# A change to a kernel

A Trainium2 kernel in Tile for eight cores. Each change is traced through the code before it is run; then its result is given, and at the end why.

## The inputs

From the reference program:

~~~python
kernel_name = 'mk_prb_d2_jaxref_r8_d37282'
~~~

The reference program's inputs, by name, type and shape, before any split over the cores:

~~~text
L0_attn_x: bfloat16 [2, 512, 256]
L0_attn_wq_idx: bfloat16 [256, 2048]
L0_attn_wk_idx: bfloat16 [256, 128]
L0_attn_w_iw: bfloat16 [256, 16]
L0_attn_wq: bfloat16 [256, 2048]
L0_attn_wk: bfloat16 [256, 128]
L0_attn_wv: bfloat16 [256, 128]
L0_attn_wo: bfloat16 [2048, 256]
L0_ffn_w_router: bfloat16 [256, 8]
L0_ffn_w_gate: bfloat16 [8, 256, 512]
L0_ffn_w_up: bfloat16 [8, 256, 512]
L0_ffn_w_down: bfloat16 [8, 512, 256]
L1_attn_A_log: bfloat16 [256, 16]
L1_attn_D_skip: bfloat16 [256]
L1_attn_W_x: bfloat16 [256, 96]
L1_attn_W_dt: bfloat16 [64, 256]
L1_attn_b_dt: bfloat16 [256]
L1_ffn_w_gate: bfloat16 [256, 1024]
L1_ffn_w_up: bfloat16 [256, 1024]
L1_ffn_w_down: bfloat16 [1024, 256]
~~~

## The kernel

This version passes the check below.

~~~python
import numpy as np
import ml_dtypes
import concourse.bass as bass
import concourse.tile as tile
from concourse import mybir
F32 = mybir.dt.float32
BF = mybir.dt.bfloat16
H16 = mybir.dt.float16
ALU = mybir.AluOpType
ACTF = mybir.ActivationFunctionType
GRP = [list(range(8))]
NEG = -1.0e30
def input_shard_spec():
    return {
        "L0_attn_x": ("core_a", None, None),
        "L1_attn_A_log": (("core_b", "hbm"), None),
        "L1_attn_W_dt": (None, ("core_b", "hbm")),
        "L1_attn_b_dt": (("core_b", "hbm"),),
    }
def _tables():
    p = np.arange(128)
    eye = np.eye(128, dtype=np.float32)
    cbf = np.concatenate([eye, NEG * eye], 1).astype(ml_dtypes.bfloat16)
    sumsel = (p[:, None] // 16 == np.arange(8)[None]).astype(np.float32)
    fold = (p[:, None] % 32 == np.arange(32)[None]).astype(np.float32)
    c16 = np.concatenate([eye, sumsel, fold], 1).astype(np.float16)
    grp = (p[:, None] // 32 == np.arange(4)[None]).astype(np.float32)
    eye = np.concatenate([eye, np.tile(fold, (1, 4)), grp], 1)
    j, r, i = np.meshgrid(np.arange(4), np.arange(4), np.arange(32), indexing="ij")
    key = (128 * j + 4 * i + r).reshape(-1)
    mask = np.stack([(key[None] > (4 * p + rr)[:, None]) for rr in range(4)]).astype(ml_dtypes.bfloat16)
    par = np.stack([np.broadcast_to(np.arange(2) == r % 2, (128, 2)) for r in range(4)]).astype(ml_dtypes.bfloat16)
    mask = np.concatenate([mask, par], 2)
    before = (p[:, None] < p[None]).astype(np.float32)
    slots = np.broadcast_to(np.arange(1, 65, dtype=np.float32), (128, 64))
    disp = np.concatenate([before, slots], 1).astype(np.float16)
    ids = np.zeros((4, 128, 2, 2, 128), np.float16)
    for dg in range(4):
        for c in range(64):
            d = 64 * dg + c
            for th in range(2):
                ids[dg, d % 128, th, d // 128, 64 * th + c] = 1.0
    return cbf, c16, eye, mask, ids.reshape(4, 128, 512), disp
def kernel(tc, ins, outs):
    nc = tc.nc
    out = outs[0]
    v, s, g, t_, sy = nc.vector, nc.scalar, nc.gpsimd, nc.tensor, nc.sync
    cbf_d, c16_d, eye_d, mask_d, ids_d, disp_d = [nc.inline_tensor(a, name=f"tab{i}") for i, a in enumerate(_tables())]
    from contextlib import ExitStack, nullcontext
    with ExitStack() as st:
        W = st.enter_context(tc.sbuf_pool(name="w", bufs=1))
        A = st.enter_context(tc.sbuf_pool(name="a", bufs=1))
        R = st.enter_context(tc.sbuf_pool(name="rot", bufs=4))
        PS = st.enter_context(tc.psum_pool(name="ps", bufs=3))
        PM = st.enter_context(tc.psum_pool(name="pm", bufs=3))
        PA = st.enter_context(tc.psum_pool(name="pa", bufs=1))
        E = mybir.EngineType
        st.enter_context(tc.manual_schedule(engines={E.PE, E.Activation, E.DVE, E.SP}))
        chain = [None]
        nc_engines = mybir.ALL_ENGINES
        def pool(f):
            if chain[0] is None:
                chain[0] = f().ins
            else:
                with tc.issue_after(chain[0]):
                    r = f()
                chain[0] = r.ins
            return chain[0]
        def share(dst, src, stream, **pat):
            with tc.issue_after(chain[0]) if chain[0] is not None else nullcontext():
                with tc.collective(replica_groups=GRP, shared_outs=[dst], sems=1, stream=stream) as cc:
                    (sem,) = cc.sems
                    inc = cc.remote_dma_broadcast_einops(dst, src, remote_sem=sem, **pat)
                    chain[0] = [i for i in nc.cur_bb.bb.instructions[-40:] if isinstance(i, mybir.InstRemoteDMABroadcastHostgenTriggerAnt)][-1]
                    cc.wait_inc(sem, inc, acquire=[dst])
        def ps(name, shape=(128, 512), dt=F32):
            return PS.tile(list(shape), dt, name=name, tag="mm")
        def pm(name, shape=(128, 512), dt=F32):
            return PM.tile(list(shape), dt, name=name, tag="mo")
        def mm(o, l, r, start, stop, **k):
            return t_.matmul(o, lhsT=l, rhs=r, start=start, stop=stop, **k)
        def kpn(nm):
            return ins[nm][:, :].rearrange("(k p) n -> p k n", p=128)
        xball = W.tile([128, 4, 256], BF, name="xball")
        xsrc = ins["L0_attn_x"][0].rearrange("(p r) d -> p r d", r=4)
        sy.dma_start(out=xball[:, 0:2], in_=xsrc[:, 0:2])
        s.dma_start(out=xball[:, 2:4], in_=xsrc[:, 2:4])
        s.preload_act_table_set("natural_log_exp_and_others")
        r_v = v.snap(v.partition_id() % 4)
        eye32 = W.tile([128, 260], F32, name="eye32")
        s.dma_start(out=eye32[:], in_=eye_d[:, :])
        c16 = W.tile([128, 168], H16, name="c16")
        sy.dma_start(out=c16[:], in_=c16_d[:, :])
        wsm = W.tile([128, 2, 24], BF, name="wsm")
        s.dma_start(out=wsm[:, :, 0:16], in_=kpn("L0_attn_w_iw"))
        s.dma_start(out=wsm[:, :, 16:24], in_=kpn("L0_ffn_w_router"))
        wqi = W.tile([128, 2, 2048], BF, name="wqi")
        wkk = W.tile([128, 2, 384], BF, name="wkk")
        for q in range(4):
            sy.dma_start(out=wqi[:, :, q * 512:(q + 1) * 512], in_=kpn("L0_attn_wq_idx")[:, :, q * 512:(q + 1) * 512])
            if q == 1:
                sy.dma_start(out=wkk[:, :, 0:128], in_=kpn("L0_attn_wk_idx"))
        cbf = W.tile([128, 256], BF, name="cbf")
        sy.dma_start(out=cbf[:], in_=cbf_d[:, :])
        p_s = sy.snap(sy.partition_id())
        r_s = p_s % 4
        disp = W.tile([128, 192], H16, name="disp")
        sy.dma_start(out=disp[:], in_=disp_d[:, :])
        c01p = W.tile([128, 514], BF, name="c01")
        c01 = c01p[:, 0:512]
        sy.dma_start(out=c01p[:], in_=mask_d[bass.ds(r_s, 1), :, :].squeeze(0))
        ident16 = c16[:, 0:128]
        identbf = cbf[:, 0:128]
        negid = cbf[:, 128:256]
        wxr = W.tile([128, 2, 2, 8, 16], BF, name="wxr")
        wxT = W.tile([64, 2, 128], BF, name="wxT")
        eps = W.tile([128, 1], F32, name="eps")
        zt = W.tile([128, 512], H16, name="zt")
        v.memset(zt[:], 0.0)
        v.memset(eps[:], 1e-5)
        ones = W.tile([128, 1], F32, name="ones")
        v.memset(ones[:], 1.0)
        def warm(n):
            o = ps("warm")
            for _ in range(n):
                mm(o[:], zt[:, 0:128], zt[:], True, True)
        warm(8)
        b4_t = t_.snap((t_.partition_id() // 4) * 4)
        pT = A.tile([128, 4, 4, 16, 32], BF, name="pT")
        vaug = A.tile([128, 4, 129], BF, name="vaug")
        wz = W.tile([128, 2, 2, 128], H16, name="wz")
        dmat = A.tile([128, 2, 256], H16, name="dmat")
        diag = A.tile([128, 4, 640], H16, name="diag")
        v.memset(diag[:], 0.0)
        def stats(src, mv):
            st6 = R.tile([128, 6], F32, name="st6", tag="st6")
            v.bn_stats(out=st6[:], in_=src)
            v.bn_aggr(out=mv, in_=st6[:])
        def rstd(var, n, nm):
            rs = R.tile([128, n], F32, name=nm + "r", tag=f"rs{n}")
            ve = R.tile([128, n], F32, name=nm + "e", tag=f"ve{n}")
            s.activation(ve[:], var, ACTF.Ln, bias=eps[:])
            s.activation(rs[:], ve[:], ACTF.Exp, scale=-0.5)
            return rs
        def norm(dst, src, mean, rs):
            v.tensor_scalar(out=dst, in0=src, scalar1=mean, scalar2=rs, op0=ALU.subtract, op1=ALU.mult)
        xo = A.tile([128, 256], BF, name="xo")
        v.tensor_copy(xo[:], xball[:, bass.ds(r_v, 1), :].squeeze(1))
        mv1 = A.tile([128, 2], F32, name="mv1")
        stats(xo[:], mv1[:])
        rs1 = rstd(mv1[:, 1:2], 1, "ln1")
        mvb = A.tile([128, 4, 2], F32, name="mvb")
        rsb = []
        xn32 = A.tile([128, 256], F32, name="xn32")
        for q in range(2):
            for r in (2 * q, 2 * q + 1):
                stats(xball[:, r, :], mvb[:, r, :])
            if q == 0:
                rsb.append(rstd(mvb[:, 0:2, 1], 2, "lnb0"))
                norm(xn32[:], xo[:], mv1[:, 0:1], rs1[:])
        w32 = W.tile([128, 2, 24], F32, name="w32")
        v.tensor_copy(w32[:], wsm[:])
        tp = ps("tp", (128, 2, 128))
        for k in range(2):
            t_.transpose(tp[:, k, :], xn32[:, k * 128:(k + 1) * 128], eye32[:, 0:128])
        xnT = A.tile([128, 2, 128], H16, name="xnT")
        s.copy(out=xnT[:], in_=tp[:])
        xnT32 = A.tile([128, 2, 128], F32, name="xnT32")
        s.copy(out=xnT32[:], in_=tp[:])
        rsb.append(rstd(mvb[:, 2:4, 1], 2, "lnb1"))
        xnb = A.tile([128, 4, 256], H16, name="xnb")
        for r in range(4):
            norm(xnb[:, r, :], xball[:, r, :], mvb[:, r, 0:1], rsb[r // 2][:, r % 2:r % 2 + 1])
        def proj_mm(wt, q, nm, pool=None):
            o = (pool or ps)(nm)
            for hh in range(4):
                h = 4 * q + hh
                for k in range(2):
                    mm(o[:, hh * 128:(hh + 1) * 128], wt[:, k, h * 128:(h + 1) * 128], xnT[:, k, :], k == 0, k == 1)
            return o
        def evac(eng, dst, src):
            if eng == "s":
                s.copy(out=dst, in_=src)
            else:
                v.tensor_copy(dst, src)
        qiT = A.tile([128, 2048], H16, name="qiT")
        kiT = A.tile([128, 512], H16, name="kiT")
        def qi(q, eng):
            o = proj_mm(wqi, q, "qi", pm if q > 0 else ps)
            evac(
                eng,
                qiT[:, q * 512:(q + 1) * 512].rearrange("p (g h t) -> p g h t", g=4, h=4),
                o[:].rearrange("p (h g t) -> p g h t", h=4, g=4),
            )
        qi(0, "s")
        qi(1, "s")
        lg = PA.tile([128, 24], F32, name="lg", tag="pa0")
        for k in range(2):
            mm(lg[:], xnT32[:, k, :], w32[:, k, :], k == 0, k == 1)
        o2 = proj_mm(wqi, 2, "qi", pm)
        iw = A.tile([128, 24], F32, name="iw")
        v.tensor_copy(iw[:], lg[:])
        rw = A.tile([128, 16, 4], F32, name="rw")
        v.tensor_tensor(
            out=rw[:],
            in0=iw[:, 0:16].unsqueeze(2).broadcast_to([128, 16, 4]),
            in1=eye32[:, 256:260].unsqueeze(1).broadcast_to([128, 16, 4]),
            op=ALU.mult,
        )
        xb = A.tile([128, 2, 512], H16, name="xb")
        for k in range(2):
            tq = ps("tq", (128, 4, 128), H16)
            for r in range(4):
                t_.transpose(tq[:, r, :], xnb[:, r, k * 128:(k + 1) * 128], ident16)
            dst = xb[:, k, :].rearrange("p (j r i) -> p r j i", j=4, r=4)
            src = tq[:].rearrange("p r (j i) -> p r j i", j=4)
            if k == 0:
                s.copy(out=dst, in_=src)
            else:
                v.tensor_copy(dst, src)
        evac("s", qiT[:, 1024:1536].rearrange("p (g h t) -> p g h t", g=4, h=4), o2[:].rearrange("p (h g t) -> p g h t", h=4, g=4))
        o3 = proj_mm(wqi, 3, "qi", pm)
        pw = PA.tile([128, 4, 4, 4], F32, name="pw", tag="pa1")
        mm(pw[:].rearrange("p q h g -> p (q h g)"), eye32[:, 128:256], rw[:].rearrange("p h g -> p (h g)"), True, True)
        pwm = A.tile([128, 4, 4, 4], F32, name="pwm")
        v.tensor_tensor(
            out=pwm[:].rearrange("p q h g -> p q g h"),
            in0=pw[:].rearrange("p q h g -> p q g h"),
            in1=eye32[:, 256:260].unsqueeze(1).unsqueeze(1).broadcast_to([128, 4, 4, 4]),
            op=ALU.mult,
        )
        iwp = A.tile([128, 4, 4], F32, name="iwp")
        v.tensor_reduce(out=iwp[:], in_=pwm[:].rearrange("p q h g -> p q g h"), axis=mybir.AxisListType.X, op=ALU.add)
        o = ps("ki")
        for k in range(2):
            mm(o[:], wkk[:, k, 0:128], xb[:, k, :], k == 0, k == 1)
        s.copy(out=kiT[:], in_=o[:])
        evac("s", qiT[:, 1536:2048].rearrange("p (g h t) -> p g h t", g=4, h=4), o3[:].rearrange("p (h g t) -> p g h t", h=4, g=4))
        exd = W.tile([128, 16, 8, 16], H16, name="exd")
        pool(lambda: g.tensor_copy(exd[:], ident16.rearrange("p (i d) -> p i d", d=8).unsqueeze(3).broadcast_to([128, 16, 8, 16])))
        wq = W.tile([128, 2, 2048], BF, name="wq")
        for q, nm in ((1, "L0_attn_wk"), (2, "L0_attn_wv")):
            sy.dma_start(out=wkk[:, :, q * 128:(q + 1) * 128], in_=kpn(nm))
        for q in range(4):
            sy.dma_start(out=wq[:, :, q * 512:(q + 1) * 512], in_=kpn("L0_attn_wq")[:, :, q * 512:(q + 1) * 512])
        wge = W.tile([128, 2, 512], BF, name="wge")
        sy.dma_start(out=wge[:], in_=ins["L0_ffn_w_gate"][bass.ds(p_s, 1), :, :].squeeze(0).rearrange("(k p) n -> p k n", p=128))
        wue = W.tile([128, 2, 512], BF, name="wue")
        sy.dma_start(out=wue[:], in_=ins["L0_ffn_w_up"][bass.ds(p_s, 1), :, :].squeeze(0).rearrange("(k p) n -> p k n", p=128))
        wde = W.tile([128, 4, 256], BF, name="wde")
        wo = W.tile([128, 16, 256], BF, name="wo")
        for q in range(4):
            pool(lambda: g.tensor_tensor(
                out=diag[:, q].rearrange("p (g c) -> p g c", g=4)[:, :, 0:32],
                in0=c16[:, 136:168].unsqueeze(1).broadcast_to([128, 4, 32]),
                in1=iwp[:, q].unsqueeze(2).broadcast_to([128, 4, 32]),
                op=ALU.mult,
            ))
        pool(lambda: g.memset(vaug[:, :, 128:129], 1.0))
        pool(lambda: g.memset(wz[:], 0.0))
        rt = iw[:, 16:24]
        mx = A.tile([128, 8], F32, name="mx")
        v.max(out=mx[:], in_=rt)
        ex = A.tile([128, 8], F32, name="ex")
        nmx = A.tile([128, 1], F32, name="nmx")
        v.tensor_scalar(out=nmx[:], in0=mx[:, 0:1], scalar1=-1.0, scalar2=None, op0=ALU.mult)
        s.activation(ex[:], rt, ACTF.Exp, bias=nmx[:])
        sel = A.tile([128, 8], H16, name="sel")
        v.tensor_scalar(out=sel[:], in0=rt, scalar1=mx[:, 1:2], scalar2=None, op0=ALU.is_ge)
        rk = PA.tile([128, 8], F32, name="rk", tag="pa1")
        mm(rk[:], disp[:, 0:128], sel[:], True, True)
        rkm = A.tile([128, 8], H16, name="rkm")
        v.scalar_tensor_tensor(out=rkm[:], in0=rk[:], scalar=1.0, in1=sel[:], op0=ALU.add, op1=ALU.mult)
        P = A.tile([128, 8, 64], H16, name="P")
        v.tensor_tensor(
            out=P[:],
            in0=disp[:, 128:192].unsqueeze(1).broadcast_to([128, 8, 64]),
            in1=rkm[:].unsqueeze(2).broadcast_to([128, 8, 64]),
            op=ALU.is_equal,
        )
        xn16 = A.tile([128, 256], H16, name="xn16")
        pool(lambda: g.tensor_copy(xn16[:], xn32[:]))
        xdT = A.tile([128, 8, 2, 64], H16, name="xdT")
        xall = A.tile([128, 8, 128], H16, name="xall")
        def dispatch(k):
            o = pm("xd")
            mm(o[:], xn16[:, k * 128:(k + 1) * 128], P[:].rearrange("p e s -> p (e s)"), True, True)
            s.copy(out=xdT[:, :, k, :], in_=o[:].rearrange("p (e s) -> p e s", e=8))
        kT = A.tile([128, 512], H16, name="kT")
        qT = A.tile([128, 2048], H16, name="qT")
        hT = A.tile([128, 4, 512], BF, name="hT")
        o = ps("v")
        for j in range(4):
            for k in range(2):
                mm(o[:, j * 128:(j + 1) * 128], xb[:, k, j * 128:(j + 1) * 128], wkk[:, k, 256:384], k == 0, k == 1)
        v.tensor_copy(vaug[:, :, 0:128], o[:].rearrange("p (j d) -> p j d", j=4))
        def qp(q, eng):
            o = proj_mm(wq, q, "q")
            evac(eng, qT[:, q * 512:(q + 1) * 512], o[:])
        ips = PA.tile([128, 512], F32, name="ips", tag="pa0")
        rls = {}
        banks = []
        for q in (0, 2):
            banks += [[(q, 3)], [(q, 0), (q, 2)], [(q, 1), (q + 1, 1)], [(q + 1, 0), (q + 1, 2)], [(q + 1, 3)]]
        def L(b):
            o = ps("L")
            off = 0
            for q, gt in banks[b]:
                n = 128 * gt + 128
                mm(o[:, off:off + n], qiT[:, (4 * q + gt) * 128:(4 * q + gt + 1) * 128], kiT[:, 0:n], True, True)
                off += n
            rl = R.tile([128, 512], H16, name="rl", tag="rl")
            if b % 2 == 0:
                s.activation(rl[:], o[:], ACTF.Relu)
            else:
                v.tensor_scalar(out=rl[:], in0=o[:], scalar1=0.0, scalar2=None, op0=ALU.max)
            rls[b] = rl
        L(0)
        L(1)
        L(2)
        mm(ips[:], negid, c01, True, False)
        for b in range(10):
            off = 0
            for q, gt in banks[b]:
                n = 128 * gt + 128
                mm(ips[:, 0:n], diag[:, q, 128 * gt:128 * gt + 128], rls[b][:, off:off + n], False, b == 9)
                off += n
            if b + 3 < 10:
                L(b + 3)
            if b == 1:
                comb = A.tile([128, 8], F32, name="comb")
                csum = A.tile([128, 1], F32, name="csum")
                crec = A.tile([128, 1], F32, name="crec")
                v.scalar_tensor_tensor(out=comb[:], in0=rt, scalar=mx[:, 1:2], in1=ex[:], op0=ALU.is_ge, op1=ALU.mult)
                v.tensor_reduce(out=csum[:], in_=comb[:], axis=mybir.AxisListType.X, op=ALU.add)
                v.reciprocal(out=crec[:], in_=csum[:])
                v.tensor_scalar(out=comb[:], in0=comb[:], scalar1=crec[:], scalar2=None, op0=ALU.mult)
                cw = A.tile([128, 2, 8], F32, name="cw")
                v.tensor_tensor(
                    out=cw[:],
                    in0=comb[:].unsqueeze(1).broadcast_to([128, 2, 8]),
                    in1=c01p[:, 512:514].unsqueeze(2).broadcast_to([128, 2, 8]),
                    op=ALU.mult,
                )
                dispatch(0)
            if b == 2:
                dispatch(1)
                share(xall[:], xdT[:].rearrange("p e k s -> p e (k s)"), "g1", rearrange="R p S f -> S p R f")
                Pc = A.tile([128, 8, 2, 64], BF, name="Pc")
                for h in range(2):
                    pool(lambda: g.tensor_tensor(out=Pc[:, :, h, :], in0=P[:], in1=cw[:, h, :].unsqueeze(2).broadcast_to([128, 8, 64]), op=ALU.mult))
                s.copy(out=wde[0:1, 0, 0:1], in_=xdT[0:1, 0, 1, 0:1])
                sy.dma_start(out=wde[:], in_=ins["L0_ffn_w_down"][bass.ds(p_s, 1), :, :].squeeze(0).rearrange("(k p) n -> p k n", p=128))
                for q in range(2):
                    sy.dma_start(out=wo[:, 8 * q:8 * q + 8, :], in_=ins["L0_attn_wo"][1024 * q:1024 * q + 1024, :].rearrange("(h p) n -> p h n", p=128))
                wx = W.tile([128, 2, 96], BF, name="wx")
                sy.dma_start(out=wx[:], in_=kpn("L1_attn_W_x"))
                wdt = W.tile([64, 64], BF, name="wdt")
                sy.dma_start(out=wdt[:], in_=ins["L1_attn_W_dt"][:, :])
                bdt = W.tile([128, 1], BF, name="bdt")
                for q in range(2):
                    sy.dma_start(out=bdt[q * 64:(q + 1) * 64, :], in_=ins["L1_attn_b_dt"][:].unsqueeze(1))
                alog = W.tile([128, 8], BF, name="alog")
                dsk = W.tile([128, 2], BF, name="dsk")
                with nc.allow_non_contiguous_dma(reason="tiny tables"):
                    sy.dma_start(out=alog[:], in_=ins["L1_attn_A_log"][:, :].rearrange("(i d) n -> (d n) i", i=8))
                    sy.dma_start(out=dsk[:], in_=ins["L1_attn_D_skip"][:].rearrange("(k p) -> p k", p=128))
                wg2 = W.tile([128, 2, 1024], BF, name="wg2")
                sy.dma_start(out=wg2[:], in_=kpn("L1_ffn_w_gate"))
                wu2 = W.tile([128, 2, 1024], BF, name="wu2")
                sy.dma_start(out=wu2[:], in_=kpn("L1_ffn_w_up"))
                ids = W.tile([128, 2, 2, 128], H16, name="ids")
                sy.dma_start(out=ids[:], in_=ids_d[bass.ds(r_s, 1), :, :].squeeze(0).rearrange("p (h k n) -> p h k n", h=2, k=2))
                wd2 = W.tile([128, 2, 4, 256], BF, name="wd2")
                sy.dma_start(out=wd2[:], in_=ins["L1_ffn_w_down"][:, :].rearrange("(h p j) n -> p h j n", p=128, j=4))
        m8 = A.tile([128, 4, 8], F32, name="m8")
        wk0 = A.tile([128, 512], F32, name="wk0")
        wk1 = A.tile([128, 512], F32, name="wk1")
        cur = ips
        for q in range(4):
            v.max(out=m8[:, q, :], in_=cur[:])
            if q < 3:
                nxt = wk0 if q % 2 == 0 else wk1
                v.match_replace(out=nxt[:], in_to_replace=m8[:, q, :], in_values=cur[:], imm_value=-3.0e38)
                cur = nxt
        m01 = A.tile([128, 512], BF, name="m01")
        v.scalar_tensor_tensor(out=m01[:], in0=ips[:], scalar=m8[:, 3, 7:8], in1=c01, op0=ALU.is_ge, op1=ALU.is_gt)
        s.preload_act_table_set("silu_and_others")
        def unit(ht, direct):
            og = pm("eg")
            ou = pm("eu")
            for o, wt in ((og, wge), (ou, wue)):
                for k in range(2):
                    mm(
                        o[:].rearrange("p (r s) -> p r s", r=8),
                        wt[:, k, ht * 128:(ht + 1) * 128],
                        xall[:, :, k * 64:(k + 1) * 64],
                        k == 0,
                        k == 1,
                    )
            sg = R.tile([128, 512], BF, name="sg", tag="hh")
            s.activation(sg[:], og[:], ACTF.Silu)
            dst = hT[:, ht, :]
            if direct:
                v.tensor_tensor(out=dst, in0=ou[:], in1=sg[:], op=ALU.mult)
            else:
                us = R.tile([128, 512], BF, name="eus", tag="us")
                s.copy(out=us[:], in_=ou[:])
                pool(lambda: g.tensor_tensor(out=dst, in0=us[:], in1=sg[:], op=ALU.mult))
        scale = float(128 ** -0.5)
        qv = qT[:].rearrange("p (h t) -> p h t", h=16)
        ys = A.tile([128, 8, 256], BF, name="ys")
        def S(j, h0, nh):
            n = 128 - 32 * j
            o = ps("S")
            ov = o[:, 0:nh * n].rearrange("p (h t) -> p h t", h=nh)
            mm(ov, kT[:, j * 128:(j + 1) * 128], qv[:, h0:h0 + nh, 32 * j:128], True, True)
            s.activation(pT[:, j, j:4, h0:h0 + nh, :], ov.rearrange("p h (g t) -> p g h t", t=32), ACTF.Exp, scale=scale)
        def keep(j, h0, nh, eng):
            pv = pT[:, j, j:4, h0:h0 + nh, :]
            mv = mT[:, j, 32 * j:128].rearrange("p (g t) -> p g t", t=32)
            eng.tensor_tensor(out=pv, in0=pv, in1=mv.unsqueeze(2).broadcast_to([128, 4 - j, nh, 32]), op=ALU.mult)
        ysv = ys[:].rearrange("p (q h) f -> p q h f", h=2)
        def down(q):
            o = pm("ey", (128, 2, 256))
            for hh in range(2):
                pr = 2 * q + hh
                for ht in range(4):
                    mm(o[:, hh, :], hT[:, ht, pr * 128:(pr + 1) * 128], wde[:, ht, :], ht == 0, ht == 3)
            s.copy(out=ysv[:, 2 * q:2 * q + 2, 0, :], in_=o[:])
            pool(lambda: g.tensor_copy(ysv[:, 2 * q:2 * q + 2, 1, :], ysv[:, 2 * q:2 * q + 2, 0, :]))
        PcT = A.tile([128, 8, 128], BF, name="PcT")
        def combine():
            o = ps("pt", (128, 8, 128), BF)
            for e in range(8):
                t_.transpose(o[:, e, :], Pc[:, e].rearrange("p h s -> p (h s)"), identbf)
            s.copy(out=PcT[:], in_=o[:])
        on = A.tile([128, 16, 128], BF, name="on")
        rden = A.tile([128, 16], F32, name="rden")
        oT = A.tile([128, 16, 128], BF, name="oT")
        x1p = PA.tile([128, 256], F32, name="x1p", tag="pa0")
        def PV(h0, nh, act=False):
            o = pm("o", (128, 3, 129))
            for hh in range(nh):
                q, gt = divmod(h0 + hh, 4)
                for j in range(gt + 1):
                    mm(o[:, hh, :], pT[:, j, gt, 4 * q:4 * q + 4, :].rearrange("p h t -> p (h t)"), vaug[:, j, :], j == 0, j == gt)
            v.reciprocal(out=rden[:, h0:h0 + nh], in_=o[:, 0:nh, 128])
            if act:
                for hh in range(nh):
                    s.mul(on[:, h0 + hh, :], o[:, hh, 0:128], rden[:, h0 + hh:h0 + hh + 1])
            else:
                v.tensor_tensor(out=on[:, h0:h0 + nh, :], in0=o[:, 0:nh, 0:128], in1=rden[:, h0:h0 + nh].unsqueeze(2).broadcast_to([128, nh, 128]), op=ALU.mult)
        def T(q):
            o = pm("oT", (128, 4, 128), BF)
            for hh in range(4):
                t_.transpose(o[:, hh, :], on[:, 4 * q + hh, :], identbf)
            dst = oT[:, 4 * q:4 * q + 4, :].rearrange("p h (g t) -> p g h t", g=4)
            src = o[:].rearrange("p g (h t) -> p g h t", h=4)
            if q < 3:
                s.copy(out=dst, in_=src)
            else:
                s.copy(out=dst[:, :, 0:2], in_=src[:, :, 0:2])
                v.tensor_copy(dst[:, :, 2:4], src[:, :, 2:4])
        def WO(q):
            for hh in range(4):
                mm(x1p[:], oT[:, 4 * q + hh, :], wo[:, 4 * q + hh, :], False, q + hh == 6)
        o = ps("k")
        for k in range(2):
            mm(o[:], wkk[:, k, 128:256], xb[:, k, :], k == 0, k == 1)
        s.copy(out=kT[:], in_=o[:])
        unit(0, False)
        qp(0, "s")
        unit(1, False)
        qp(1, "s")
        unit(2, True)
        unit(3, True)
        s.preload_act_table_set("natural_log_exp_and_others")
        mt = ps("mt", (128, 4, 128), BF)
        for j in range(4):
            t_.transpose(mt[:, j, :], m01[:, j * 128:(j + 1) * 128], identbf)
        mT = A.tile([128, 4, 128], BF, name="mT")
        v.tensor_copy(mT[:], mt[:])
        for k in range(2):
            pool(lambda: g.tensor_copy(wxr[:, k], wx[:, k, 64:96].rearrange("p (q n) -> p q n", q=2).unsqueeze(2).broadcast_to([128, 2, 8, 16])))
        pool(lambda: g.memset(dmat[:], 0.0))
        S(0, 0, 4)
        S(0, 4, 4)
        qp(2, "v")
        S(1, 0, 4)
        S(1, 4, 4)
        keep(0, 0, 8, v)
        qp(3, "v")
        down(0)
        S(2, 0, 8)
        S(3, 0, 8)
        keep(1, 0, 8, v)
        keep(2, 0, 8, v)
        keep(3, 0, 8, v)
        S(0, 8, 4)
        down(1)
        yr = A.tile([128, 8, 256], BF, name="yr")
        share(yr[:], ys[:], "g2", rearrange="R p S f -> S p R f")
        S(0, 12, 4)
        mm(x1p[:], identbf, xo[:], True, False)
        PV(0, 3)
        S(1, 8, 4)
        S(1, 12, 4)
        PV(3, 3)
        keep(0, 8, 8, v)
        S(2, 8, 8)
        S(3, 8, 8)
        PV(6, 2)
        keep(1, 8, 8, v)
        keep(2, 8, 8, v)
        keep(3, 8, 8, v)
        combine()
        negA = A.tile([128, 8], F32, name="negA")
        s.activation(negA[:], alog[:], ACTF.Exp)
        T(0)
        PV(8, 3)
        T(1)
        o = ps("wxt", (64, 2, 128), BF)
        for k in range(2):
            t_.transpose(o[:, k, :], wx[:, k, 0:64], identbf)
        s.copy(out=wxT[:], in_=o[:])
        PV(11, 3)
        WO(0)
        WO(1)
        PV(14, 2)
        T(2)
        o = ps("wz", (128, 2, 64))
        for k in range(2):
            mm(o[:, k, :], wxT[:, k, :], wdt[:], True, True)
        for th in range(2):
            s.copy(out=wz[:, th, :, 64 * th:64 * th + 64], in_=o[:])
        okt = A.tile([128, 24], F32, name="okt")
        v.tensor_scalar(out=okt[:, 0:16], in0=rden[:], scalar1=1.0e-30, scalar2=None, op0=ALU.is_ge)
        v.tensor_scalar(out=okt[:, 16:24], in0=rkm[:], scalar1=64.0, scalar2=None, op0=ALU.is_le)
        okc = A.tile([128, 1], F32, name="okc")
        v.scalar_tensor_tensor(out=okt[:, 0:16], in0=rden[:], scalar=1.0e30, in1=okt[:, 0:16], op0=ALU.is_le, op1=ALU.mult)
        v.tensor_reduce(out=okc[:], in_=okt[:], axis=mybir.AxisListType.X, op=ALU.min)
        for e in range(8):
            mm(x1p[:], PcT[:, e, :], yr[:, e, :], False, False)
        T(3)
        okp = PA.tile([1, 1], F32, name="okp", tag="pa1")
        mm(okp[:], okc[:], ones[:], True, True)
        oki = A.tile([1, 1], mybir.dt.int32, name="oki")
        v.tensor_copy(oki[:], okp[:])
        WO(2)
        WO(3)
        okr = nc.values_load(oki[:], engines=nc_engines, min_val=0, max_val=128)
        big = A.tile([128, 512], F32, name="big")
        with tc.If(okr != 128):
            v.tensor_scalar(out=big[:], in0=m01[:], scalar1=1.0, scalar2=1.0e30, op0=ALU.subtract, op1=ALU.mult)
            with tc.For_i(0, 16, 1) as h:
                o = ps("fS")
                mm(o[:], qT[:, bass.ds(h * 128, 128)], kT[:], True, True)
                sm = R.tile([128, 512], F32, name="fsm", tag="dA")
                v.tensor_tensor(out=sm[:], in0=o[:], in1=big[:], op=ALU.add)
                m1 = R.tile([128, 2], F32, name="fm", tag="mvf")
                v.tensor_reduce(out=m1[:, 0:1], in_=sm[:], axis=mybir.AxisListType.X, op=ALU.max)
                v.tensor_scalar(out=m1[:, 0:1], in0=m1[:, 0:1], scalar1=-scale, scalar2=None, op0=ALU.mult)
                fp = R.tile([128, 512], BF, name="fp", tag="us")
                s.activation(fp[:], sm[:], ACTF.Exp, bias=m1[:, 0:1], scale=scale, accum_out=m1[:, 1:2])
                v.reciprocal(out=m1[:, 1:2], in_=m1[:, 1:2])
                v.tensor_scalar(out=fp[:], in0=fp[:], scalar1=m1[:, 1:2], scalar2=None, op0=ALU.mult)
                o = ps("fT", (128, 4, 128), BF)
                for j in range(4):
                    t_.transpose(o[:, j, :], fp[:, j * 128:(j + 1) * 128], identbf)
                ft = R.tile([128, 4, 128], BF, name="ft", tag="hh")
                s.copy(out=ft[:], in_=o[:])
                o = ps("fo", (128, 128))
                for j in range(4):
                    mm(o[:], vaug[:, j, 0:128], ft[:, j, :], j == 0, j == 3)
                s.copy(out=oT[:, bass.ds(h, 1), :].squeeze(1), in_=o[:])
            acc = A.tile([128, 256], F32, name="acc")
            accb = A.tile([128, 256], BF, name="accb")
            v.memset(acc[:], 0.0)
            with tc.For_i(0, 8, 1) as e:
                for wt, nm in ((wge, "gate"), (wue, "up"), (wde, "down")):
                    sy.dma_start(out=wt[:], in_=ins["L0_ffn_w_" + nm][bass.ds(e, 1), :, :].squeeze(0).rearrange("(k p) n -> p k n", p=128))
                fo_ = []
                for wt in (wge, wue):
                    o = ps("fe", (128, 4, 128))
                    for ht in range(4):
                        for k in range(2):
                            mm(o[:, ht, :], wt[:, k, ht * 128:(ht + 1) * 128], xnT[:, k, :], k == 0, k == 1)
                    fo_.append(o)
                fs = R.tile([128, 4, 128], F32, name="fs", tag="dA")
                s.activation(fs[:], fo_[0][:], ACTF.Exp, scale=-1.0)
                v.tensor_scalar(out=fs[:], in0=fs[:], scalar1=1.0, scalar2=None, op0=ALU.add)
                v.reciprocal(out=fs[:], in_=fs[:])
                v.tensor_tensor(out=fs[:], in0=fo_[0][:], in1=fs[:], op=ALU.mult)
                fh = R.tile([128, 4, 128], BF, name="fh", tag="us")
                v.tensor_tensor(out=fh[:], in0=fo_[1][:], in1=fs[:], op=ALU.mult)
                o = ps("fy", (128, 256))
                for ht in range(4):
                    mm(o[:], fh[:, ht, :], wde[:, ht, :], ht == 0, ht == 3)
                ce = R.tile([128, 1], F32, name="ce", tag="ce")
                v.tensor_copy(ce[:], comb[:, bass.ds(e, 1)])
                v.scalar_tensor_tensor(out=acc[:], in0=o[:], scalar=ce[:], in1=acc[:], op0=ALU.mult, op1=ALU.add)
            v.tensor_copy(accb[:], acc[:])
            mm(x1p[:], identbf, xo[:], True, False)
            mm(x1p[:], identbf, accb[:], False, False)
            for h in range(16):
                mm(x1p[:], oT[:, h, :], wo[:, h, :], False, h == 15)
        chain[0] = None
        x1 = A.tile([128, 256], F32, name="x1")
        mv2 = A.tile([128, 2], F32, name="mv2")
        warm(6)
        stats(x1p[:], mv2[:])
        rs2 = rstd(mv2[:, 1:2], 1, "ln2")
        s.preload_act_table_set("silu_and_others")
        xn2 = A.tile([128, 256], H16, name="xn2")
        norm(xn2[:], x1p[:], mv2[:, 0:1], rs2[:])
        tp = ps("tp2", (128, 2, 128), H16)
        for k in range(2):
            t_.transpose(tp[:, k, :], xn2[:, k * 128:(k + 1) * 128], ident16)
        xn2T = A.tile([128, 2, 128], H16, name="xn2T")
        v.tensor_copy(xn2T[:], tp[:])
        xall2 = A.tile([128, 8, 256], H16, name="xall2")
        share(xall2[:], xn2T[:].rearrange("p k t -> p (k t)"), "g3", repeat="R p f -> S p R f")
        bdt32 = A.tile([128, 1], F32, name="bdt32")
        dskf = A.tile([128, 2], F32, name="dskf")
        v.tensor_scalar(out=negA[:], in0=negA[:], scalar1=-1.0, scalar2=None, op0=ALU.mult)
        v.tensor_copy(bdt32[:], bdt[:])
        v.tensor_copy(dskf[:], dsk[:])
        for k in range(2):
            v.tensor_scalar(out=dmat[:, k, k * 128:(k + 1) * 128], in0=ident16, scalar1=dskf[:, k:k + 1], scalar2=None, op0=ALU.mult)
        wg2v = wg2[:].rearrange("p k (h q j) -> p k h j q", h=2, j=4)
        wu2v = wu2[:].rearrange("p k (h q j) -> p k h j q", h=2, j=4)
        hf = A.tile([128, 2, 4, 128], H16, name="hf")
        ha = A.tile([128, 2, 4, 128], H16, name="ha")
        sgs, ogs = [], []
        def ffn_mm(o, wt, gh):
            for j in range(4):
                for k in range(2):
                    mm(o[:, j, :], wt[:, k, gh, j, :], xn2T[:, k, :], k == 0, k == 1)
        ous = []
        for gh in range(2):
            og = pm("fg", (128, 4, 128))
            ffn_mm(og, wg2v, gh)
            sg = R.tile([128, 4, 128], F32, name="sg2", tag="dA")
            s.activation(sg[:], og[:], ACTF.Silu)
            sgs.append(sg)
        for gh in range(2):
            ou = (ps if gh == 0 else pm)("fu", (128, 4, 128))
            ffn_mm(ou, wu2v, gh)
            ous.append(ou)
        s.preload_act_table_set("natural_log_exp_and_others")
        M = A.tile([128, 2, 2, 128], H16, name="M")
        N = A.tile([128, 2, 2, 128], H16, name="N")
        def gate(gh):
            v.tensor_scalar(out=ha[:, gh].bitcast(mybir.dt.uint16), in0=hf[:, gh].bitcast(mybir.dt.uint16), scalar1=0x7FFF, scalar2=None, op0=ALU.bitwise_and)
            v.tensor_tensor(out=M[:, gh], in0=ha[:, gh, 0:2, :], in1=ha[:, gh, 2:4, :], op=ALU.max)
            v.tensor_tensor(out=N[:, gh], in0=ha[:, gh, 0:2, :], in1=ha[:, gh, 2:4, :], op=ALU.min)
        v.tensor_tensor(out=hf[:, 0], in0=ous[0][:], in1=sgs[0][:], op=ALU.mult)
        gate(0)
        hs = A.tile([128, 2, 4, 128], BF, name="hs")
        def xt(k, th=None):
            lo, hi = (0, 128) if th is None else (64 * th, 64 * th + 64)
            return xall2[:, bass.ds(b4_t, 4), k * 128 + lo:k * 128 + hi].rearrange("p r t -> p t r")
        zp = ps("zp", (128, 256))
        for th in range(2):
            for k in range(2):
                mm(zp[:].rearrange("p (t r) -> p t r", r=4), wz[:, th, k, :], xt(k, th), th + k == 0, th + k == 2)
        az = A.tile([128, 256], F32, name="az")
        s.activation(az[:], zp[:], ACTF.Abs, bias=bdt32[:])
        s.activation(az[:], az[:], ACTF.Exp, scale=-1.0)
        s.activation(az[:], az[:], ACTF.Ln, bias=1.0)
        xs = ps("xs", (128, 256))
        for th in range(2):
            for k in range(2):
                mm(xs[:].rearrange("p (t r) -> p t r", r=4), ids[:, th, k, :], xt(k, th), th + k == 0, th + k == 2)
        bc = A.tile([128, 2, 512], BF, name="bc")
        bo = []
        xs16 = A.tile([128, 256], H16, name="xs16")
        v.tensor_copy(xs16[:], xs[:])
        z = A.tile([128, 256], F32, name="z")
        v.tensor_scalar(out=z[:], in0=zp[:], scalar1=bdt32[:], scalar2=0.0, op0=ALU.add, op1=ALU.max)
        for q in range(2):
            o = pm("bcr")
            for k in range(2):
                mm(o[:].rearrange("p (t r) -> p t r", r=4), wxr[:, k, q].rearrange("p d n -> p (d n)"), xt(k), k == 0, k == 1)
            bo.append(o)
        s.copy(out=bc[:, 0, :], in_=bo[0][:])
        dt16 = A.tile([128, 256], H16, name="dt16")
        v.tensor_tensor(out=dt16[:], in0=z[:], in1=az[:], op=ALU.add)
        xr = ps("xr")
        for th in range(2):
            mm(xr[:, th * 256:(th + 1) * 256], exd[:, 8 * th].rearrange("p d n -> p (d n)"), xs16[:], True, True)
        xB = A.tile([128, 512], F32, name="xB")
        v.tensor_tensor(out=xB[:], in0=xr[:], in1=bc[:, 0, :], op=ALU.mult)
        u16 = A.tile([128, 256], H16, name="u16")
        v.tensor_tensor(out=u16[:], in0=xs16[:], in1=dt16[:], op=ALU.mult)
        yp = PA.tile([128, 256], F32, name="yp", tag="pa0")
        def yps(a):
            return yp[:, 192 * a:192 + 64 * a].rearrange("p (r d) -> p r d", r=4)
        fin = A.tile([128, 2, 4, 256], BF, name="fin")
        fo = A.tile([128, 256], BF, name="fo")
        fall = A.tile([128, 8, 256], BF, name="fall")
        yos = [A.tile([128, 192 - 128 * a], BF, name=f"yo{a}") for a in range(2)]
        yalls = [A.tile([128, 8, 192 - 128 * a], BF, name=f"yall{a}") for a in range(2)]
        tiles = {}
        def rep(i):
            dr = ps("dr")
            for th in range(2):
                mm(dr[:, th * 256:(th + 1) * 256], exd[:, 8 * th + i].rearrange("p d n -> p (d n)"), dt16[:], True, True)
            if i > 0:
                ur = pm("ur")
            for th in range(2 if i > 0 else 0):
                mm(ur[:, th * 256:(th + 1) * 256], exd[:, 8 * th + i].rearrange("p d n -> p (d n)"), u16[:], True, True)
            dA = R.tile([128, 512], F32, name="dA", tag="dA")
            if i == 0:
                s.activation(dA[:], dr[:], ACTF.Exp, scale=negA[:, i:i + 1])
            dB = R.tile([128, 512], BF, name="dB", tag="dB")
            if i == 0:
                v.tensor_tensor(out=dB[:], in0=dr[:], in1=xB[:], op=ALU.mult)
            else:
                us = R.tile([128, 512], BF, name="us", tag="us")
                s.copy(out=us[:], in_=ur[:])
                if i == 1:
                    v.tensor_tensor(out=dB[:], in0=us[:], in1=bc[:, 0, :], op=ALU.mult)
                else:
                    pool(lambda: g.tensor_tensor(out=dB[:], in0=us[:], in1=bc[:, 0, :], op=ALU.mult))
                s.activation(dA[:], dr[:], ACTF.Exp, scale=negA[:, i:i + 1])
            tiles[i] = (dA, dB)
        def scan(i):
            dA, dB = tiles[i]
            hh = R.tile([128, 512], BF, name="hh", tag="hh")
            v.tensor_tensor_scan(out=hh[:], data0=dA[:], data1=dB[:], initial=0.0, op0=ALU.mult, op1=ALU.add)
            return hh
        def ysum(i, hh):
            hc = R.tile([128, 512], BF, name="hc", tag="hc")
            v.tensor_tensor(out=hc[:], in0=hh[:], in1=bc[:, 1, :], op=ALU.mult)
            hv = hc[:].rearrange("p (t r) -> p r t", r=4)
            for r in range(4):
                mm(yps(i // 6)[:, r, 8 * (i % 6):8 * (i % 6) + 8], hv[:, r, :], c16[:, 128:136], i + r == 0, True, skip_group_check=True)
        def send(a):
            s.copy(out=yos[a][:], in_=yp[:, 192 * a:192 + 64 * a])
            share(yalls[a][:], yos[a][:], f"g5{a}", repeat="R p f -> S p R f")
        def final(a):
            lo, hi = 48 * a, 48 + 16 * a
            for b in range(2):
                v.tensor_tensor(
                    out=fin[:, b].rearrange("p r (g d) -> p r g d", g=4)[:, :, :, lo:hi],
                    in0=fall[:, 4 * b:4 * b + 4, :].rearrange("p r (g d) -> p r g d", g=4)[:, :, :, lo:hi],
                    in1=yalls[a][:, 4 * b:4 * b + 4, :].rearrange("p g (r d) -> p r g d", r=4),
                    op=ALU.add,
                )
                if a == 1:
                    (sy if b == 0 else s).dma_start(out=out[b].rearrange("(p r) d -> p r d", r=4), in_=fin[:, b])
        fps = PA.tile([128, 256], F32, name="fps", tag="pa1")
        def ffn1b():
            for k in range(2):
                mm(fps[:], xn2T[:, k, :], dmat[:, k, :], k == 0, False)
            for gh in range(2):
                for j in range(4):
                    mm(fps[:], hs[:, gh, j, :], wd2[:, gh, j, :], False, gh == 1 and j == 3)
        def ffn2():
            v.tensor_tensor(out=fo[:], in0=fps[:], in1=x1[:], op=ALU.add)
            share(fall[:], fo[:], "g4", repeat="R p f -> S p R f")
        def sparse(gh):
            v.tensor_tensor(out=ha[:, gh], in0=ha[:, gh], in1=M[:, gh, 0, :].unsqueeze(1).broadcast_to([128, 4, 128]), op=ALU.is_ge)
            pool(lambda: g.tensor_tensor(out=hs[:, gh], in0=hf[:, gh], in1=ha[:, gh], op=ALU.mult))
        rep(0)
        s.copy(out=bc[:, 1, :], in_=bo[1][:])
        s.copy(out=x1[:], in_=x1p[:])
        hh = [scan(0)]
        v.tensor_tensor(out=hf[:, 1], in0=ous[1][:], in1=sgs[1][:], op=ALU.mult)
        rep(2)
        rep(1)
        gate(1)
        v.tensor_tensor(out=M[:, :, 0, :], in0=M[:, :, 0, :], in1=M[:, :, 1, :], op=ALU.min)
        v.tensor_tensor(out=N[:, :, 0, :], in0=N[:, :, 0, :], in1=N[:, :, 1, :], op=ALU.max)
        v.tensor_tensor(out=M[:, :, 0, :], in0=M[:, :, 0, :], in1=N[:, :, 0, :], op=ALU.max)
        sparse(0)
        sparse(1)
        rep(3)
        for i in range(1, 8):
            hh.append(scan(i))
            if i + 3 < 8:
                rep(i + 3)
            if i == 3:
                ffn1b()
            ysum(i - 1, hh[i - 1])
            if i == 4:
                ffn2()
            if i == 6:
                send(0)
        ysum(7, hh[7])
        send(1)
        final(0)
        final(1)
~~~

## The check

Each version is built for the chip and then run in the instruction-level simulator with its race detector on. The run must end, and the outputs must be finite and agree with the reference within bounds. A version can fail by a data race, a semaphore race, a deadlock, NaN or inf, wrong values, a read of memory that it has not written, or a refusal by the build. The simulator fills memory that was never written with NaN and refuses most reads of bytes that still belong to an earlier tile. Tile gives a tile its slot at its first write; tiles of one tag take their slots in the order in which the code first writes them, while other ready work may be reordered; a deadlock over slots is found when the kernel is built.

## Change 1, to the kernel above

~~~diff
--- before.py
+++ after.py
@@ -109,6 +109,8 @@
         c01p = W.tile([128, 514], BF, name="c01")
         c01 = c01p[:, 0:512]
         sy.dma_start(out=c01p[:], in_=mask_d[bass.ds(r_s, 1), :, :].squeeze(0))
+        for q, nm in ((1, "L0_attn_wk"), (2, "L0_attn_wv")):
+            sy.dma_start(out=wkk[:, :, q * 128:(q + 1) * 128], in_=kpn(nm))
         ident16 = c16[:, 0:128]
         identbf = cbf[:, 0:128]
         negid = cbf[:, 128:256]
@@ -220,8 +222,15 @@
                 v.tensor_copy(dst, src)
         evac("s", qiT[:, 1024:1536].rearrange("p (g h t) -> p g h t", g=4, h=4), o2[:].rearrange("p (h g t) -> p g h t", h=4, g=4))
         o3 = proj_mm(wqi, 3, "qi", pm)
+        o = ps("ki")
+        for k in range(2):
+            mm(o[:], wkk[:, k, 0:128], xb[:, k, :], k == 0, k == 1)
         pw = PA.tile([128, 4, 4, 4], F32, name="pw", tag="pa1")
         mm(pw[:].rearrange("p q h g -> p (q h g)"), eye32[:, 128:256], rw[:].rearrange("p h g -> p (h g)"), True, True)
+        ov = ps("v")
+        for j in range(4):
+            for k in range(2):
+                mm(ov[:, j * 128:(j + 1) * 128], xb[:, k, j * 128:(j + 1) * 128], wkk[:, k, 256:384], k == 0, k == 1)
         pwm = A.tile([128, 4, 4, 4], F32, name="pwm")
         v.tensor_tensor(
             out=pwm[:].rearrange("p q h g -> p q g h"),
@@ -231,16 +240,11 @@
         )
         iwp = A.tile([128, 4, 4], F32, name="iwp")
         v.tensor_reduce(out=iwp[:], in_=pwm[:].rearrange("p q h g -> p q g h"), axis=mybir.AxisListType.X, op=ALU.add)
-        o = ps("ki")
-        for k in range(2):
-            mm(o[:], wkk[:, k, 0:128], xb[:, k, :], k == 0, k == 1)
         s.copy(out=kiT[:], in_=o[:])
         evac("s", qiT[:, 1536:2048].rearrange("p (g h t) -> p g h t", g=4, h=4), o3[:].rearrange("p (h g t) -> p g h t", h=4, g=4))
         exd = W.tile([128, 16, 8, 16], H16, name="exd")
         pool(lambda: g.tensor_copy(exd[:], ident16.rearrange("p (i d) -> p i d", d=8).unsqueeze(3).broadcast_to([128, 16, 8, 16])))
         wq = W.tile([128, 2, 2048], BF, name="wq")
-        for q, nm in ((1, "L0_attn_wk"), (2, "L0_attn_wv")):
-            sy.dma_start(out=wkk[:, :, q * 128:(q + 1) * 128], in_=kpn(nm))
         for q in range(4):
             sy.dma_start(out=wq[:, :, q * 512:(q + 1) * 512], in_=kpn("L0_attn_wq")[:, :, q * 512:(q + 1) * 512])
         wge = W.tile([128, 2, 512], BF, name="wge")
@@ -289,13 +293,9 @@
         kT = A.tile([128, 512], H16, name="kT")
         qT = A.tile([128, 2048], H16, name="qT")
         hT = A.tile([128, 4, 512], BF, name="hT")
-        o = ps("v")
-        for j in range(4):
-            for k in range(2):
-                mm(o[:, j * 128:(j + 1) * 128], xb[:, k, j * 128:(j + 1) * 128], wkk[:, k, 256:384], k == 0, k == 1)
-        v.tensor_copy(vaug[:, :, 0:128], o[:].rearrange("p (j d) -> p j d", j=4))
-        def qp(q, eng):
-            o = proj_mm(wq, q, "q")
+        v.tensor_copy(vaug[:, :, 0:128], ov[:].rearrange("p (j d) -> p j d", j=4))
+        def qp(q, eng, pool=None):
+            o = proj_mm(wq, q, "q", pool)
             evac(eng, qT[:, q * 512:(q + 1) * 512], o[:])
         ips = PA.tile([128, 512], F32, name="ips", tag="pa0")
         rls = {}
@@ -310,7 +310,10 @@
                 mm(o[:, off:off + n], qiT[:, (4 * q + gt) * 128:(4 * q + gt + 1) * 128], kiT[:, 0:n], True, True)
                 off += n
             rl = R.tile([128, 512], H16, name="rl", tag="rl")
-            if b % 2 == 0:
+            if b == 9:
+                s.activation(rl[:, 0:256], o[:, 0:256], ACTF.Relu)
+                v.tensor_scalar(out=rl[:, 256:512], in0=o[:, 256:512], scalar1=0.0, scalar2=None, op0=ALU.max)
+            elif b % 2 == 0:
                 s.activation(rl[:], o[:], ACTF.Relu)
             else:
                 v.tensor_scalar(out=rl[:], in0=o[:], scalar1=0.0, scalar2=None, op0=ALU.max)
@@ -323,7 +326,8 @@
             off = 0
             for q, gt in banks[b]:
                 n = 128 * gt + 128
-                mm(ips[:, 0:n], diag[:, q, 128 * gt:128 * gt + 128], rls[b][:, off:off + n], False, b == 9)
+                for lo, hi in ((0, 256), (256, 512)) if b == 9 else ((0, n),):
+                    mm(ips[:, lo:hi], diag[:, q, 128 * gt:128 * gt + 128], rls[b][:, off + lo:off + hi], False, b == 9 and hi == 512)
                 off += n
             if b + 3 < 10:
                 L(b + 3)
@@ -484,27 +488,27 @@
         for k in range(2):
             pool(lambda: g.tensor_copy(wxr[:, k], wx[:, k, 64:96].rearrange("p (q n) -> p q n", q=2).unsqueeze(2).broadcast_to([128, 2, 8, 16])))
         pool(lambda: g.memset(dmat[:], 0.0))
+        qp(2, "v", pm)
+        qp(3, "v", pm)
         S(0, 0, 4)
         S(0, 4, 4)
-        qp(2, "v")
         S(1, 0, 4)
+        keep(0, 0, 8, v)
         S(1, 4, 4)
-        keep(0, 0, 8, v)
-        qp(3, "v")
+        S(2, 0, 8)
+        keep(1, 0, 8, v)
         down(0)
-        S(2, 0, 8)
         S(3, 0, 8)
-        keep(1, 0, 8, v)
         keep(2, 0, 8, v)
         keep(3, 0, 8, v)
         S(0, 8, 4)
+        S(0, 12, 4)
         down(1)
         yr = A.tile([128, 8, 256], BF, name="yr")
         share(yr[:], ys[:], "g2", rearrange="R p S f -> S p R f")
-        S(0, 12, 4)
+        S(1, 8, 4)
         mm(x1p[:], identbf, xo[:], True, False)
         PV(0, 3)
-        S(1, 8, 4)
         S(1, 12, 4)
         PV(3, 3)
         keep(0, 8, 8, v)
@@ -716,7 +720,10 @@
                 s.activation(dA[:], dr[:], ACTF.Exp, scale=negA[:, i:i + 1])
             dB = R.tile([128, 512], BF, name="dB", tag="dB")
             if i == 0:
-                v.tensor_tensor(out=dB[:], in0=dr[:], in1=xB[:], op=ALU.mult)
+                dr2 = pm("dr2")
+                for th in range(2):
+                    mm(dr2[:, th * 256:(th + 1) * 256], exd[:, 8 * th].rearrange("p d n -> p (d n)"), dt16[:], True, True)
+                v.tensor_tensor(out=dB[:], in0=dr2[:], in1=xB[:], op=ALU.mult)
             else:
                 us = R.tile([128, 512], BF, name="us", tag="us")
                 s.copy(out=us[:], in_=ur[:])
~~~

### Trace

1. Hunks, in order.
 - Hunk 1: the `L0_attn_wk` and `L0_attn_wv` loads into `wkk[:, :, 128:384]` move up on the SP queue, after `c01p`.
 - Hunks 2 to 4: the `ki` matmuls move before `pw`. The value projection moves after `pw` as `ov = ps("v")` (tag `mm`, 3 banks). Its copy into `vaug` stays in place. `qp` gains a `pool` argument.
 - Hunks 5 and 6: `L(9)`'s relu is split over ScalarE and VectorE by column halves, and the last `ips` matmul becomes two of 256 columns.
 - Hunk 7: `qp(2)` and `qp(3)` take tag `mo` and run before the `S` calls. The `S`, `keep` and `down` calls are reordered.
 - Hunk 8: `rep(0)` computes a second copy, `dr2 = pm("dr2")`, tag `mo`, for VectorE.

2. Weights. `wkk` is allocated before the new DMA lines. Columns 0:128 come from `wk_idx`, 128:256 from `wk` and 256:384 from `wv`, so the three writes are disjoint and each is made once. The `ov` matmuls read 256:384 and the later `k` matmuls read 128:256; both follow the DMAs in the code, so tracked dependencies supply the waits. SP reaches these lines after `mask_d` loads, which wait on nothing from compute. No cycle starts here.

3. Names. Between the moved `o = ps("ki")` and `s.copy(out=kiT[:], in_=o[:])`, does anything rebind `o`? The lines between bind `pw`, `ov`, `pwm` and `iwp` and never `o`, so the copy reads the `ki` bank. `S` assigns its own local `ov`, and its use comes long after. In `qp`, the parameter `pool` hides the outer function `pool` only inside `qp`, whose body calls `proj_mm` and `evac`; `proj_mm` does `(pool or ps)(nm)`, giving `ps` for None and `pm` otherwise.

4. Tag `mm` early. The order is warm, tp, qi0, tq0, tq1, ki, v, L0, L1, L2. Even in the strictest rotation, `ki` follows `qi0` (ScalarE evacuation, already emitted), `v` follows `tq0` (`s.copy` to `xb`), L0 follows `tq1` (VectorE copy), and L1 follows `ki` (`s.copy` to `kiT`). L2 follows `v`, released by `v.tensor_copy(vaug...)`, which is written before `L(0)`. That VectorE copy sits behind `rkm` and `P`, which need `rk`; the `rk` matmul is on TensorE before `L(0)`. No circular wait. The `pwm` operation needs `pw`, now behind `ki`, which needs both `xb` copies; both are emitted earlier on ScalarE and VectorE.

5. Split relu. `banks[9]` is `[(3, 3)]`, so n = 512 and off = 0. ScalarE writes rl 0:256 and VectorE 256:512, and all 512 columns are written. Both engines read one PSUM bank. The Trainium skill's PSUM page says reads by two engines of one bank and quadrant collide even at disjoint columns. The framework's bank tracker serializes any same-bank pair of two engines within a tensor, so VectorE's read waits for ScalarE's. The rl slot (4 bufs) last held `rls[5]`, consumed by the b = 5 matmul; `L(9)` is issued in the b = 6 trip. That reuse is ordered.

6. Split accumulation. At b = 0 (q = 0, gt = 3) the tuple is `((0, 512),)`, a single write as before; at b = 4 (q = 1, gt = 3) likewise. At b = 9 the pieces are 0:256 and 256:512, both with start False and the same `diag` block, so each column receives one addition. The stop flag is False then True. Could the first half stay open? On the chip `last_mm` has no observable effect by the PSUM page, so the sums are right. A check of groups exists (`skip_group_check` elsewhere), and its treatment of half a bank cannot be read from the printed lines; one group in one bank is opened once and closed by its final matmul. A small risk remains.

7. Attention order. `keep(0,0,8)` follows `S(0,0,4)` and `S(0,4,4)`; `keep(1,0,8)` follows both `S(1,...)`; `keep(2)` and `keep(3)` follow `S(2,0,8)` and `S(3,0,8)`. For the second half, `S(0,8,4)`, `S(0,12,4)`, `S(1,8,4)` and `S(1,12,4)` all precede `keep(0,8,8)` and `keep(1,8,8)`. `PV(0,3)` reads heads 0..3 after all four first-half `keep` calls. `S(0,8,4)` reads `qT` from `qp(2)`, now earlier. Every read has its writer ahead of it.

8. Tag `mo` there: eg0 eu0 eg1 eu1 eg2 eu2 eg3 eu3 q2 q3 ey0 ey1. By rotation q2 needs eu2 (VectorE multiply, emitted), q3 needs eg3 (Silu), ey0 needs eu3, ey1 needs q2 (VectorE evacuation, ahead of every `keep`). The first `PV` needs q3, also evacuated. Each releasing instruction precedes the waiter's dependents in its engine's order.

9. Tail `mo`: fg0, fg1, fu1, bcr0, bcr1, then dr2. Three banks: bcr0 and bcr1 take those of fg0 and fg1, freed by the Silu calls. `fu1` (`ous[1]`) is still held, because `hf[:, 1]` is written after `rep(0)` and `scan(0)`. `bcr1` is also held, as its copy to `bc[:, 1, :]` follows `rep(0)`. Would `dr2` have to wait for `fu1`? Under fixed rotation that would be a cycle: the VectorE product into `dB` waits for `dr2`, and the release of `fu1` stands behind it in the manual VectorE order.

10. Slots are, however, taken from a free pool at first write, not by rotation. `s.copy(out=bc[:, 0, :], in_=bo[0][:])` is written before `rep(0)` and frees bcr0's bank; it waits only on the `bcr` matmuls, already issued. So one bank is free for `dr2`. Then `ur` of `rep(2)` has a bank: dr2's, after `dB`, or fu1's, after `hf[:, 1]`; both are emitted before it. `ur` of `rep(1)` and `rep(3)` find banks from bcr1 and earlier `ur` copies. No cycle with a free pool.

11. `dr2` values. It uses `exd[:, 8 * th]`, the same as `dr` at i = 0, two halves each start and stop, both written before the read. VectorE reads one PSUM tensor (`dr2`) and SBUF `xB`, legal. `dr` is read by ScalarE alone, in another bank. No new SBUF tile is added.

12. Weighing. No unwritten read, name clash or unordered access was found. The riskiest new access is the bank for `dr2`; it is closed by the earlier `s.copy(out=bc[:, 0, :], in_=bo[0][:])` together with free-pool slot allocation. The half-closed `ips` group is the lesser doubt. The forecast is that the version passes; if not, a slot deadlock at build is the likeliest failure.

Verdict before the run: it passes the check (chance of passing: 80 in 100).

### Result

The version passed the check.

## Why change 1 passed

A near version read memory that it had not written, or went out of bounds:

~~~text
concourse.bass_interp.WorkerFailure: Worker process crashed during simulation: 1 (exit code 1), 2 (exit code 1), 3 (exit code 1), 4 (exit code 1), 5 (exit code 1), 6 (exit code 1), 7 (exit code 1)
Worker 1 raised RuntimeError: Attempt to read data for sbuf tensor wkk_128 (id: 11) accessed memory that's uninitialized
(The other workers' errors are in this exception's `raised`, and on stderr.)
~~~

From that version to this one:

~~~diff
--- before.py
+++ after.py
@@ -110,4 +110,6 @@
         c01 = c01p[:, 0:512]
         sy.dma_start(out=c01p[:], in_=mask_d[bass.ds(r_s, 1), :, :].squeeze(0))
+        for q, nm in ((1, "L0_attn_wk"), (2, "L0_attn_wv")):
+            sy.dma_start(out=wkk[:, :, q * 128:(q + 1) * 128], in_=kpn(nm))
         ident16 = c16[:, 0:128]
         identbf = cbf[:, 0:128]
@@ -244,6 +246,4 @@
         pool(lambda: g.tensor_copy(exd[:], ident16.rearrange("p (i d) -> p i d", d=8).unsqueeze(3).broadcast_to([128, 16, 8, 16])))
         wq = W.tile([128, 2, 2048], BF, name="wq")
-        for q, nm in ((1, "L0_attn_wk"), (2, "L0_attn_wv")):
-            sy.dma_start(out=wkk[:, :, q * 128:(q + 1) * 128], in_=kpn(nm))
         for q in range(4):
             sy.dma_start(out=wq[:, :, q * 512:(q + 1) * 512], in_=kpn("L0_attn_wq")[:, :, q * 512:(q + 1) * 512])
~~~

The change moves the value projection up to just after the `pw` matmul, so `wkk[:, k, 256:384]` is now read much earlier in the code. Dependencies come from the accesses in the order the code makes them: a read waits for writes already issued, and nothing makes it wait for a write issued later.

The `for q, nm in ((1, "L0_attn_wk"), (2, "L0_attn_wv")):` loop supplies columns 128:256 and 256:384. The change moves it to directly after the `c01p` load, ahead of the `ov` matmuls, so those wait for the `wv` load.

The near version differs only in leaving that loop after `wq = W.tile(...)`, behind the moved `ov` matmuls. Columns 256:384 then had no writer before their read, and worker 1 stopped with "Attempt to read data for sbuf tensor wkk_128 (id: 11) accessed memory that's uninitialized". The message names the tensor, not the reader; the `ov` matmuls are the likely one, because `ki` reads 0:128, loaded under `if q == 1`, and the `k` projection of 128:256 still follows the old place of the loop.

In the passing kernel before the change, the projection stood after that loop. The rule comes from the code order and the message.

On a chip. No chip run of this version is shown, and a pass in the simulator leaves that open.

The trace in hindsight. Step 2 decided it: "both follow the DMAs in the code, so tracked dependencies supply the waits". That is the line the near version lacks, though step 12 names `dr2` as the riskiest access instead.

Step 4 holds in its first pairing, "`ki` follows `qi0`". With three banks and its own list, tp, qi0, tq0, tq1, ki, `ki` is two after tq0, and three back is qi0, so the recount confirms it; L2 after v also holds. Step 8's recount holds: q2 after eu2, q3 after eg3, ey0 after eu3. 

The pass settles the doubts over the split `ips` stop flag (step 6) and the bank for `dr2` (steps 9 and 10) for the build and simulator.

To carry over. When a matmul is moved earlier, check that the load of exactly the columns it reads is also issued before it in the code, since a load left behind gives that read nothing to wait for.
